# A change to a kernel

A Trainium2 kernel in raw Bass for eight cores. Each change is traced through the code before it is run; then its result is given, and at the end why.

## The inputs

From the reference program:

~~~python
kernel_name = 'mk_seq_postln_d1_jaxref_2048_7a1d29'
def setup_inputs(seed: int = 0):
    np.random.seed(seed)
    _w = jnp.asarray
    def _L0_attn_setup():
        import jax, jax.numpy as jnp
        import numpy as np
        B, T, D = (4, 2048, 2048)
        HS, NH, NG = (128, 16, 4)
        R = NH // NG
        key = jax.random.key(seed)
        ks = jax.random.split(key, 8)
        s = 0.02
        return {'x': jax.random.normal(ks[0], (B, T, D), dtype=jnp.float32), 'WQ': jax.random.normal(ks[1], (HS * NH, D), dtype=jnp.float32) * s, 'bQ': jax.random.normal(ks[2], (HS * NH,), dtype=jnp.float32) * s, 'WK': jax.random.normal(ks[3], (HS * NG, D), dtype=jnp.float32) * s, 'bK': jax.random.normal(ks[4], (HS * NG,), dtype=jnp.float32) * s, 'WV': jax.random.normal(ks[5], (HS * NG, D), dtype=jnp.float32) * s, 'bV': jax.random.normal(ks[6], (HS * NG,), dtype=jnp.float32) * s, 'proj': jax.random.normal(ks[7], (HS * NH, D), dtype=jnp.float32) * s}
    _L0_attn_in = _L0_attn_setup()
    def _L0_ffn_setup():
        import jax, jax.numpy as jnp
        import numpy as np
        B, S, H, I = (1, 64, 2048, 6144)
        def _quantized_matmul(x, w, scale):
            wq = w.astype(jnp.float8_e4m3fn).astype(x.dtype)
            y = jnp.einsum('bsi,io->bso', x, wq)
            return y * scale
        key = jax.random.key(seed)
        ks = jax.random.split(key, 7)
        return {'x': jax.random.normal(ks[0], (B, S, H), dtype=jnp.float32), 'gate_w': jax.random.normal(ks[1], (H, I), dtype=jnp.float32) * 0.02, 'up_w': jax.random.normal(ks[2], (H, I), dtype=jnp.float32) * 0.02, 'down_w': jax.random.normal(ks[3], (I, H), dtype=jnp.float32) * 0.02, 'gate_scale': jax.random.uniform(ks[4], (I,), dtype=jnp.float32, minval=0.5, maxval=1.5), 'up_scale': jax.random.uniform(ks[5], (I,), dtype=jnp.float32, minval=0.5, maxval=1.5), 'down_scale': jax.random.uniform(ks[6], (H,), dtype=jnp.float32, minval=0.5, maxval=1.5)}
    _L0_ffn_in = _L0_ffn_setup()
    _d = {
        "L0_attn_x": _L0_attn_in["x"],
        "L0_attn_WQ": _L0_attn_in["WQ"],
        "L0_attn_bQ": _L0_attn_in["bQ"],
        "L0_attn_WK": _L0_attn_in["WK"],
        "L0_attn_bK": _L0_attn_in["bK"],
        "L0_attn_WV": _L0_attn_in["WV"],
        "L0_attn_bV": _L0_attn_in["bV"],
        "L0_attn_proj": _L0_attn_in["proj"],
        "L0_ffn_gate_w": _L0_ffn_in["gate_w"],
        "L0_ffn_up_w": _L0_ffn_in["up_w"],
        "L0_ffn_down_w": _L0_ffn_in["down_w"],
        "L0_ffn_gate_scale": _L0_ffn_in["gate_scale"],
        "L0_ffn_up_scale": _L0_ffn_in["up_scale"],
        "L0_ffn_down_scale": _L0_ffn_in["down_scale"],
    }
    _x0 = _d["L0_attn_x"]
    _d["L0_attn_x"] = jax.random.normal(jax.random.fold_in(jax.random.key(seed), 1), (4, 2048, 2048), dtype=_x0.dtype)
    del _x0
    return _d
~~~

## The kernel

This version passes the check below. Parts that the changes do not touch are left out, as marked.

~~~python
import contextlib
import numpy as np
import ml_dtypes
import concourse.bass as bass
import concourse.mybir as mybir
from concourse.bass_utils import run_bass_kernel_spmd
from concourse.alu_op_type import AluOpType
AF = mybir.ActivationFunctionType
AX = mybir.AxisListType
F32 = mybir.dt.float32
BF16 = mybir.dt.bfloat16
I32 = mybir.dt.int32
ADD, SUB, MUL, MAXOP = AluOpType.add, AluOpType.subtract, AluOpType.mult, AluOpType.max
BAND, BOR = AluOpType.bitwise_and, AluOpType.bitwise_or
INV_SQRT_HS = 0.08838834764831845
B, T, D, I = 4, 2048, 2048, 6144
DC, IC, NQ, NTOK = D // 128, I // 128, 8, 1024
NCORES = 2 * B
CHUNKS = [[0, 3, 4, 7, 8, 11, 12, 15], [1, 2, 5, 6, 9, 10, 13, 14]]
EXT = [256 * (q + 1) for q in range(NQ)]
EXPBITS, HALFBIT = 0x7F800000, 0x00400000
SHIFT = float(2 ** 20)
MAGIC_MIN = 1.5 * 2.0 ** 14
PIECES = [(k, i, p) for i in range(2) for k in "gu" for p in range(2)]
NP_EARLY = len(PIECES)
STEP_P = []
# ... lines 27 to 33 left out
NPC = len(PIECES)
assert NPC == 288
ND_AT = [sum(1 for x in PIECES[:j + 1] if x[0] == "d") for j in range(NPC)]
PIECE = {x: j for j, x in enumerate(PIECES)}
NF0 = 42
SPILL = {x: j for j, x in enumerate((i, h) for i in range(IC) for h in range(2) if h or i >= NF0)}
NX = 96
KV_FIRST = {0: 0, 1: 16, 2: 64, 3: 80}
Q_FIRST = {0: 32, 1: 48}
SQN, XFN, WRN = 6, 4, 4
def phase_of(n):
    for sc, f in KV_FIRST.items():
        if f <= n < f + DC:
            return ("kv", sc, n - f)
    for h, f in Q_FIRST.items():
        if f <= n < f + DC:
            return ("q", h, n - f)
PHASES = [(0, "kv", 0, 0), (16, "kv", 1, 8), (32, "q", 0, 16), (48, "q", 1, 20), (64, "kv", 2, 24), (80, "kv", 3, 32)]
EVICT_AFTER = {f + DC - 1 + 5: (f, kind, k, e0) for f, kind, k, e0 in PHASES if f + DC - 1 + 5 < NX}
EVICT_END = PHASES[-1]
WQ_AT = {12 + (5 * w) // 4: w for w in range(DC)}
RND_A1 = {66: 1, 67: 1, 70: 1, 71: 1, 74: 1, 75: 1, 78: 1, 79: 1}
assert sum(RND_A1.values()) == NP_EARLY
NG = [(EXT[q] + 511) // 512 for q in range(NQ)]
GW = [[min(512, EXT[q] - 512 * g) for g in range(NG[q])] for q in range(NQ)]
G0 = [sum(NG[:q]) for q in range(NQ + 1)]
SCOL = [0, 512, 1024] + [0] * (NQ - 3)
GROUPS = [(q, g) for q in range(NQ) for g in range(NG[q])]
PROJ_AT = [0, 0, 2, 2, 0, 0, 0, 0]
SCORE_AT = [3, 4, 5, 6, 7, None, None, None]
def last_group(n):
    q, g = GROUPS[n]
    return g == NG[q] - 1
TURNS = [("p", *GROUPS[0]), ("p", *GROUPS[1])]
for _n, (_q, _g) in enumerate(GROUPS):
    if last_group(_n) and _q:
        TURNS.append(("z", _q - 1, -1))
    if _n + 2 < len(GROUPS):
        TURNS.append(("p", *GROUPS[_n + 2]))
TURNS.append(("z", NQ - 1, -1))
TURN = {x: j for j, x in enumerate(TURNS)}
def build_program():
    nc = bass.Bass("TRN2", target_bir_lowering=False)
    dram = lambda n, s, d, k="ExternalInput": nc.dram_tensor(n, s, d, kind=k).ap()
    x_seq_t = dram("x_seq_t", [D, T], F32)
    x_own_t = dram("x_own_t", [D, NTOK], F32)
    x_own = dram("x_own", [NQ, 128, D], F32)
# ... lines 81 to 100 left out
    BASE = 16512
    def at(n, kb, s, d):
        return nc.alloc_sbuf_tensor_at(n, s, d, offset=BASE + int(kb * 1024))
    def sem(n):
        return es.enter_context(nc.semaphore(n))
    BVI = at("BVI", 0, [128, 512], F32)
    QW = [at(f"QW{p}", 2 + 4 * p, [128, 1024], F32) for p in range(4)]
    QM = [at(f"QM{p}", 18 + 4 * p, [128, 1024], F32) for p in range(2)]
    WG = [at(f"WG{p}", 26 + 8 * p, [128, 2048], BF16) for p in range(2)]
    WU = [at(f"WU{p}", 30 + 8 * p, [128, 2048], BF16) for p in range(2)]
    KH = [at(f"KH{s}", 42 + 16 * s, [128, 2048], BF16) for s in range(4)]
    KL = [at(f"KL{s}", 46 + 16 * s, [128, 2048], BF16) for s in range(4)]
    VH = [at(f"VH{s}", 50 + 16 * s, [128, 2048], BF16) for s in range(4)]
    VL = [at(f"VL{s}", 54 + 16 * s, [128, 2048], BF16) for s in range(4)]
    WKR = [at(f"WKR{i}", 58 + 4 * i, [128, 512], F32) for i in range(WRN)]
    WVR = [at(f"WVR{i}", 60 + 4 * i, [128, 512], F32) for i in range(WRN)]
    WQH = at("WQH", 74, [128, DC * 512], BF16)
    WQL = at("WQL", 90, [128, DC * 512], BF16)
    WQX = [at("WQXa", 106, [128, 2048], F32), at("WQXb", 2, [128, 2048], F32)]
    WQT = at("WQT", 114, [128, 1024], F32)
    WQR = [at(f"WQR{i}", 118 + 2 * i, [128, 512], F32) for i in range(2)]
    QZ = at("QZ", 106, [128, 8 * 2 * 4 * 128], BF16)
    WKH = at("WKH", 122, [128, DC * 512], BF16)
    WKL = at("WKL", 138, [128, DC * 512], BF16)
    WVH = at("WVH", 154, [128, DC * 512], BF16)
    WVL = at("WVL", 170, [128, DC * 512], BF16)
    SQH = [at(f"SQH{i}", 186 + 2 * i, [128, 512], BF16) for i in range(SQN)]
    SQL = [at(f"SQL{i}", 187 + 2 * i, [128, 512], BF16) for i in range(SQN)]
    XF = [at(f"XF{i}", 198 + 2 * i, [128, 512], F32) for i in range(XFN)]
    PSH = at("PSH", 122, [128, 4 * D], BF16)
    PSL = at("PSL", 138, [128, 4 * D], BF16)
# ... lines 132 to 135 left out
    ZH = at("ZH", 180, [128, 512], BF16)
    ZL = at("ZL", 181, [128, 512], BF16)
    PT = [at(f"PT{i}", 182 + 2 * i, [128, 1024], BF16) for i in range(3)]
    MSK = [at(f"MSK{i}", 188 + i, [128, 512], BF16) for i in range(2)]
    PRJ = [at(f"PRJ{i}", (2, 10, 18, 198)[i], [128, D], F32) for i in range(4)]
    R = [at(f"R{i}", 154 + 8 * i, [128, D], F32) for i in range(2)]
    XNH = [at(f"XNH{i}", 170 + 8 * i, [128, D], BF16) for i in range(2)]
    XNL = [at(f"XNL{i}", 174 + 8 * i, [128, D], BF16) for i in range(2)]
    XO = [at(f"XO{i}", 190 + 8 * i, [128, D], F32) for i in range(2)]
    XT = [at(f"XT{i}", 42 + 32 * i, [128, 4, 2, DC, 128], BF16) for i in range(2)]
    GS = [at(f"GS{i}", 190 + 2 * i, [128, 512], F32) for i in range(2)]
    FF = [at(f"FF{i}", 194 + 2 * i, [128, 512], F32) for i in range(2)]
    FO = [at(f"FO{i}", 198 + 2 * i, [128, 1024], BF16) for i in range(2)]
    DO = [at(f"DO{i}", 202 + 2 * i, [128, 1024], BF16) for i in range(2)]
    F0 = [at(f"F0_{i}", 106 + 2 * i, [128, 1024], BF16) for i in range(NF0)]
    WD = [at(f"WD{i}", 2 + 4 * i, [128, 2048], BF16) for i in range(6)]
    DSC = at("DSC", 26, [128, D], F32)
    Y = [at(f"Y{i}", 42 + 8 * i, [128, D], F32) for i in range(4)]
    F0T = at("F0T", 106 + 2 * NF0, [128, 1024 * (IC - NF0)], BF16)
    F1 = [at(f"F1_{g}", (74 if g < 4 else 106) + 8 * g, [128, 4096], BF16) for g in range(12)]
    WDL = WD[0:2] + [at(f"WDL{i}", 106 + 4 * i, [128, 2048], BF16) for i in range(8)] + \
        [at(f"WDL{i}", 34 + 4 * (i - 8), [128, 2048], BF16) for i in range(8, 10)]
    TD = [at(f"TD{i}", 202 + 2 * i, [128, 512], F32) for i in range(2)]
    small = [BASE + 206 * 1024]
    def sm(n, cols, d=F32):
        t = nc.alloc_sbuf_tensor_at(n, [128, cols], d, offset=small[0])
        small[0] += -(-cols * (2 if d == BF16 else 4) // 32) * 32
        assert small[0] <= 229344
        return t
    IDB = sm("IDB", 128, BF16)
    GSC, USC = sm("GSC", IC), sm("USC", IC)
    BQR, BQ8, BQS, BK = sm("BQR", 16), sm("BQ8", 8), sm("BQS", 4), sm("BK", 4)
    NEGM = [sm(f"NEGM{i}", 1) for i in range(2)]
    RS = [sm(f"RS{i}", 4) for i in range(2)]
    RSUM = sm("RSUM", 1)
    RR = [sm(f"RR{i}", 1) for i in range(4)]
    STATS = sm("STATS", 96)
    MV, VE, SD, R0, T1, RSTD, NMR = [sm(n, 8) for n in ("MV", "VE", "SD", "R0", "T1", "RSTD", "NMR")]
    with contextlib.ExitStack() as st:
        PSA = st.enter_context(nc.psum_tensor("PSA", [128, 2048], F32))
        PSB = st.enter_context(nc.psum_tensor("PSB", [128, 2048], F32))
    with contextlib.ExitStack() as st:
        st.enter_context(nc.psum_tensor("PSA_again", [128, 2048], F32))
        TB = [st.enter_context(nc.psum_tensor(f"TB{i}", [128, 1024], BF16)) for i in range(4)]
    bank = [PSA[:, 512 * i:512 * (i + 1)] for i in range(4)] + [PSB[:, 512 * i:512 * (i + 1)] for i in range(4)]
# ... lines 181 to 191 left out
    s_wqa, s_wqr, s_wqh, s_wql = sem("wq_halved"), sem("wq_reduced"), sem("wq_hi"), sem("wq_lo")
    s_bk7, s_eh, s_el = sem("bank_summed"), sem("bank_hi"), sem("bank_lo")
    s_s, s_mx, s_ex, s_rr = sem("scores"), sem("max_ready"), sem("exp_done"), sem("rowsum_ready")
    s_ph, s_t, s_ev, s_pv = sem("p_split"), sem("pz_transposed"), sem("pzt_copied"), sem("pv_matmul")
    s_z, s_zh, s_zl = sem("z_scaled"), sem("z_hi"), sem("z_lo")
    s_pj = [sem(f"proj_in{p}") for p in range(4)]
    s_psh, s_psl = sem("proj_hi"), sem("proj_lo")
    s_xo = [sem(f"xo_in{p}") for p in range(2)]
    s_pm, s_ra, s_var, s_sd, s_rstd = sem("out_matmul"), sem("out_added"), sem("var_ready"), sem("std_ready"), sem("rstd_ready")
    s_nh, s_n1, s_nl = sem("xn_hi"), sem("xn_done"), sem("xn_lo")
    s_th = [sem(f"xn_hi_turned{p}") for p in range(2)]
# ... lines 203 to 207 left out
    s_gm, s_um, s_gs, s_f, s_fh, s_fl = sem("gate_matmul"), sem("up_matmul"), sem("silu_done"), sem("f_done"), sem("f_hi"), sem("f_lo")
# ... lines 209 to 213 left out
    def bank_done(e, f, kind, k, b):
        nb = 8 if kind == "kv" else 4
        if b == nb - 1:
            e.wait_ge(s_xd, f + DC)
        else:
            before = sum((7 if p[1] == "kv" else 3) for p in PHASES if p[0] < f)
            e.wait_ge(s_bk7, before + b + 1)
    def qz(q, hl, gg):
        o = ((q * 2 + hl) * 4 + gg) * 128
        return QZ[:, o:o + 128]
    def q_half(h, hl, oc):
        v = QZ[:].rearrange("p (q l g c) -> p q l g c", q=8, l=2, g=4)
        return v[:, 4 * h:4 * h + 4, hl, oc, :]
    def sy(e):
# ... lines 228 to 242 left out
        e.wait_ge(s_xd, NX - 4)
        for i in range(2):
            e.dma_start(out=MSK[i][:], in_=masks[i]).then_inc(s_msk, 16)
        e.wait_ge(s_psl, 4)
        e.dma_start(out=XO[1][:], in_=x_own[0]).then_inc(s_xo[1], 16)
        e.wait_ge(s_t, TURN["p", 7, 3] + 1)
        e.dma_start(out=XO[0][:], in_=x_own[1]).then_inc(s_xo[0], 16)
        for t in range(NQ):
            if t + 2 < NQ:
                e.wait_ge(s_ra, 4 * (t + 1))
                e.dma_start(out=XO[(t + 1) % 2][:], in_=x_own[t + 2]).then_inc(s_xo[(t + 1) % 2], 16)
            e.wait_ge(s_nh, t + 1)
            e.dma_start(out=XT[t // 4][:, t % 4, 0], in_=XNH[t % 2][:], transpose=True).then_inc(s_th[t % 2], 16)
            e.wait_ge(s_n1, t + 1)
            if t < 7:
                e.dma_start(out=sc_x1[t], in_=R[t % 2][:]).then_inc(s_x1o[t % 2], 16)
            e.wait_ge(s_nl, t + 1)
            e.dma_start(out=XT[t // 4][:, t % 4, 1], in_=XNL[t % 2][:], transpose=True).then_inc(s_tl[t % 2], 16)
        e.dma_start(out=sc_x1[7], in_=R[1][:]).then_inc(s_x1o[1], 16)
        for (i, h), m in SPILL.items():
            e.wait_ge(s_fl, 2 * i + h + 1)
            e.dma_start(out=sc_f[h, i], in_=FO[m % 2][:]).then_inc(s_fo[m % 2], 16)
            if i == 46 and h == 1:
# ... lines 266 to 268 left out
                for dk in range(6):
                    e.dma_start(out=WD[dk][:], in_=sc_d[dk]).then_inc(s_wd[dk], 16)
                e.wait_ge(s_um, 2 * 47)
                e.dma_start(out=DSC[:], in_=dscb).then_inc(s_ds, 16)
        for m in range(2):
            e.wait_ge(s_fo[m], 16 * (len(SPILL) // 2))
        e.dma_start(out=F0T[:].rearrange("p (i c) -> p i c", c=1024),
                    in_=sc_f[0, NF0:IC].rearrange("i p c -> p i c")).then_inc(s_f0, 16)
        for dk in range(6, 86):
            h, c, g = dk // 48, dk // 12 % 4, dk % 12
# ... lines 279 to 292 left out
                e.dma_start(out=WDL[dk - 62][:], in_=sc_d[dk - 26]).then_inc(s_wl3, 16)
        y_out(e, 1)
        e.wait_ge(s_yo, 16 * 11)
    def f1_load(e, g):
        e.dma_start(out=F1[g][:].rearrange("p (i c) -> p i c", c=1024),
                    in_=sc_f[1, 4 * g:4 * g + 4].rearrange("i p c -> p i c")).then_inc(s_f1[g], 16)
    def y_out(e, h):
        for t in range(4):
            if h and t == 3:
                for c in range(4):
                    sl = slice(c * 512, (c + 1) * 512)
                    e.wait_ge(s_yn, 8 + c)
                    e.dma_start(out=y[7][:, sl], in_=Y[3][:, sl]).then_inc(s_yo, 16)
            else:
                e.wait_ge(s_yn, 4 * h + t + 1)
                e.dma_start(out=y[4 * h + t], in_=Y[t][:]).then_inc(s_yo, 16)
    def gp(e):
# ... lines 310 to 316 left out
        def load(j):
            k, i, p = PIECES[j]
            src = {"g": wgate, "u": wup, "d": wdown}[k]
            e.dma_start(out=QW[j % 4][:], in_=src[i][:, p * 1024:(p + 1) * 1024]).then_inc(s_qw[j % 4], 16)
        e.wait_ge(s_wqa, DC)
        for j in range(4):
            load(j)
        for j in range(NP_EARLY):
            e.wait_ge(s_qd, j + 1)
            if j + 4 < NP_EARLY:
                load(j + 4)
        for r in range(4):
            for gg in range(4):
                src = proj[(gg + 4 * r) * 128:(gg + 4 * r + 1) * 128, :]
                if r == 0:
                    if gg == 3:
                        e.wait_ge(s_xl, NX)
                    e.dma_start(out=PRJ[gg][:], in_=src).then_inc(s_pj[gg], 16)
                else:
                    e.wait_ge(s_pj[gg], 16 * r)
                    e.dma_start(out=PRJ[gg][:], in_=src, accum_op=ADD).then_inc(s_pj[gg], 16)
        e.wait_ge(s_psl, 4)
        for j in range(NP_EARLY, NP_EARLY + 4):
            load(j)
        for j in range(NP_EARLY, NPC):
# ... lines 342 to 348 left out
    def ac(e):
        nv = [0]
        def shift(n, last):
            for j in range(nv[0], min(nv[0] + n, last)):
                e.wait_ge(s_qw[j % 4], 16 * (j // 4 + 1))
                if j >= 2:
                    e.wait_ge(s_qd, j - 1)
                e.activation(QM[j % 2][:], QW[j % 4][:], AF.Copy, bias=0.0, scale=SHIFT).then_inc(s_qv, 1)
            nv[0] = min(nv[0] + n, last)
        e.dma_start(out=XF[0][:], in_=x_seq_t[0:128, 0:512]).then_inc(s_xf[0], 16)
        e.wait_ge(s_zero, 1)
        e.activation(SD[:, 0:1], R0[:, 0:1], AF.Copy)
        for dst, src in ((IDB, eyeb), (BQR, bq), (BK, bk), (GSC, gsc), (USC, usc), (BVI, bvb)):
            e.dma_start(out=dst[:], in_=src).then_inc(s_const, 16)
        def evict_hi(f, kind, k, e0):
            if kind == "kv":
                for b in range(8):
                    bank_done(e, f, kind, k, b)
                    if b < 4:
                        e.activation(KH[k][:, b * 512:(b + 1) * 512], bank[b], AF.Identity,
                                     bias=BK[:, b:b + 1], scale=1.0).then_inc(s_eh, 1)
                    else:
                        e.activation(VH[k][:, (b - 4) * 512:(b - 3) * 512], bank[b], AF.Copy).then_inc(s_eh, 1)
            else:
                if k == 0:
                    e.wait_ge(s_bqs, 1)
                for oc in range(4):
                    bank_done(e, f, kind, k, oc)
                    e.activation(q_half(k, 0, oc), bank[4 * k + oc].rearrange("p (a b) -> p a b", b=128),
                                 AF.Identity, bias=BQS[:, oc:oc + 1], scale=1.0).then_inc(s_eh, 1)
        for n in range(NX):
            if n < DC and n:
                e.wait_ge(s_wr[n % WRN], 32 * (n // WRN + 1) - (16 if n % WRN == 0 else 0))
                e.activation(WKH[:, n * 512:(n + 1) * 512], WKR[n % WRN][:], AF.Copy)
                e.activation(WVH[:, n * 512:(n + 1) * 512], WVR[n % WRN][:], AF.Copy).then_inc(s_wh, 1)
            e.wait_ge(s_xf[n % XFN], 16 * (n // XFN + 1))
            if n >= SQN:
                e.wait_ge(s_xd, n - SQN + 1)
            e.activation(SQH[n % SQN][:], XF[n % XFN][:], AF.Copy).then_inc(s_xh, 1)
            if n == 0:
                e.wait_ge(s_wv0, 16)
                e.activation(WVH[:, 0:512], WVR[0][:], AF.Copy).then_inc(s_wh, 1)
            if n - 1 in WQ_AT:
                w = WQ_AT[n - 1]
                e.wait_ge(s_wqr, w + 1)
                e.activation(WQH[:, w * 512:(w + 1) * 512], WQR[w % 2][:], AF.Copy).then_inc(s_wqh, 1)
            if n in EVICT_AFTER:
                e.wait_ge(s_const, 96)
                evict_hi(*EVICT_AFTER[n])
            if n == 64:
                shift(1, NP_EARLY)
            if n in RND_A1:
                shift(1, NP_EARLY)
        evict_hi(*EVICT_END)
        def expo(q, g):
            if g == 0:
                e.wait_ge(s_mx, q + 1)
                if q >= 2:
                    e.wait_ge(s_ph, G0[q - 1])
                    e.wait_ge(s_rr, q - 1)
            w = GW[q][g]
            o = SCOL[q] + g * 512
            e.activation(P32[q % 2][:, g * 512:g * 512 + w], PSA[:, o:o + w], AF.Exp, bias=NEGM[q % 2][:],
                         scale=1.0, accum_out=RS[q % 2][:, g:g + 1]).then_inc(s_ex, 1)
        def pt_copy(q, g):
            n, j, w = G0[q] + g, TURN["p", q, g], GW[q][g]
            e.wait_ge(s_t, j + 1)
            if n >= 3:
                e.wait_ge(s_pv, n - 2)
            e.activation(PT[n % 3][:, 0:2 * w], TB[j % 2][:, 0:2 * w], AF.Copy).then_inc(s_ev, 1)
        def zt_copy(q):
            j = TURN["z", q, -1]
            e.wait_ge(s_t, j + 1)
            e.activation(QZ[:, q * 1024:(q + 1) * 1024], TB[j % 2][:], AF.Copy).then_inc(s_ev, 1)
        expo(0, 0)
        expo(1, 0)
        pt_copy(0, 0)
# ... lines 426 to 428 left out
        for q in range(NQ):
            x = SCORE_AT[q]
            for g in range(NG[q]):
                n = G0[q] + g
                if last_group(n) and q:
                    zt_copy(q - 1)
                if n + 2 < len(GROUPS):
                    pt_copy(*GROUPS[n + 2])
                if g == 0:
                    for gg in range(sum(PROJ_AT[:q]), sum(PROJ_AT[:q + 1])):
                        e.wait_ge(s_pj[gg], 64)
                        e.activation(PSH[:, gg * D:(gg + 1) * D], PRJ[gg][:], AF.Copy).then_inc(s_psh, 1)
                if x:
                    for k in range(NG[x]) if last_group(n) else ():
                        if k >= min(g, NG[x]):
                            expo(x, k)
                    if not last_group(n) and g < NG[x]:
                        expo(x, g)
            e.wait_ge(s_z, q + 1)
            e.activation(ZH[:], Z32[:], AF.Copy).then_inc(s_zh, 1)
        zt_copy(7)
        def norm(t):
            rs, nm = RSTD[:, t % 2:t % 2 + 1], NMR[:, t % 2:t % 2 + 1]
            e.wait_ge(s_rstd, t + 1)
            if t >= 2:
                e.wait_ge(s_th[t % 2], 16 * (t // 2))
            e.activation(XNH[t % 2][:], R[t % 2][:], AF.Identity, bias=nm, scale=rs).then_inc(s_nh, 1)
            e.activation(R[t % 2][:], R[t % 2][:], AF.Identity, bias=nm, scale=rs).then_inc(s_n1, 1)
# ... lines 457 to 459 left out
            norm(t)
        def silu(k):
            i, h = k // 2, k % 2
            e.wait_ge(s_gm, k + 1)
            if k >= 2:
                e.wait_ge(s_f, k - 1)
            e.activation(GS[h][:], bank[4 * (i % 2) + h], AF.Silu, scale=GSC[:, i:i + 1]).then_inc(s_gs, 1)
        def f_hi(k):
            i, h = k // 2, k % 2
            e.wait_ge(s_f, k + 1)
            m = SPILL.get((i, h))
            if m is not None and m >= 2:
                e.wait_ge(s_fo[m % 2], 16 * (m // 2))
            if k == 48:
                e.wait_ge(s_x1o[0], 64)
                e.wait_ge(s_x1o[1], 64)
            e.activation(f_slot(i, h)[:, 0:512], FF[h][:], AF.Copy).then_inc(s_fh, 1)
        e.wait_ge(s_psl, 4)
        shift(1, NPC)
        for i in range(IC + 1):
# ... lines 480 to 497 left out
    def f_slot(i, h):
        m = SPILL.get((i, h))
        return F0[i] if m is None else FO[m % 2]
    def dv(e):
        nr = [0]
        def rnd(n):
            for j in range(nr[0], nr[0] + n):
# ... lines 505 to 513 left out
                else:
                    out = (WG if k == "g" else WU)[i % 2][:, p * 1024:(p + 1) * 1024]
                    if i >= 2:
                        e.wait_ge(s_gm if k == "g" else s_um, 2 * (i - 1))
                e.tensor_scalar(mi, mi, EXPBITS, HALFBIT, BAND, BOR)
                e.drain()
                e.scalar_tensor_tensor(w[:], m[:], MAGIC_MIN, w[:], MAXOP, SUB)
# ... lines 521 to 523 left out
        def evict_lo(f, kind, k, e0):
            if kind == "kv":
                for b in range(8):
                    e.wait_ge(s_eh, e0 + b + 1)
                    if b < 4:
                        e.scalar_tensor_tensor(KL[k][:, b * 512:(b + 1) * 512], bank[b], BK[:, b:b + 1],
                                               KH[k][:, b * 512:(b + 1) * 512], ADD, SUB).then_inc(s_el, 1)
                    else:
                        o = (b - 4) * 512
                        e.tensor_tensor(VL[k][:, o:o + 512], bank[b], VH[k][:, o:o + 512], SUB).then_inc(s_el, 1)
            else:
                for oc in range(4):
                    e.wait_ge(s_eh, e0 + oc + 1)
                    e.scalar_tensor_tensor(q_half(k, 1, oc), bank[4 * k + oc].rearrange("p (a b) -> p a b", b=128),
                                           BQS[:, oc:oc + 1], q_half(k, 0, oc), ADD, SUB).then_inc(s_el, 1)
        def wq_lo(w):
            e.wait_ge(s_wqh, w + 1)
            e.tensor_tensor(WQL[:, w * 512:(w + 1) * 512], WQR[w % 2][:], WQH[:, w * 512:(w + 1) * 512], SUB
                            ).then_inc(s_wql, 1)
        e.memset(R0[:], 0.0).then_inc(s_zero, 1)
        for n in range(NX):
# ... lines 545 to 574 left out
            if n == 8:
# ... lines 576 to 578 left out
                e.drain()
                e.tensor_tensor(BQS[:], BQ8[:, 0:4], BQ8[:, 4:8], ADD).then_inc(s_bqs, 1)
                e.drain()
            if n in EVICT_AFTER:
# ... lines 583 to 586 left out
        def rowmax(q):
            e.wait_ge(s_s, q + 1)
            if q >= 2:
                e.wait_ge(s_ex, G0[q - 1])
            e.tensor_reduce(NEGM[q % 2][:], PSA[:, SCOL[q]:SCOL[q] + EXT[q]], AX.X, MAXOP, negate=True
                            ).then_inc(s_mx, 1)
        def p_split(q, first, end):
            for g in range(first, min(end, NG[q])):
                sl = slice(g * 512, g * 512 + GW[q][g])
                e.wait_ge(s_ex, G0[q] + g + 1)
                if q >= 2:
                    e.wait_ge(s_t, TURN["p", q - 2, min(g, NG[q - 2] - 1)] + 1)
                ph, pl = PHh[q % 2], PLl[q % 2]
                e.tensor_copy(ph[:, sl], P32[q % 2][:, sl])
                e.drain()
                e.tensor_tensor(pl[:, sl], P32[q % 2][:, sl], ph[:, sl], SUB).then_inc(s_ph, 1)
            if end < NG[q]:
                return
            e.tensor_reduce(RSUM[:], RS[q % 2][:, 0:NG[q]], AX.X, ADD)
            e.drain()
            e.reciprocal(RR[q % 4][:], RSUM[:])
            e.drain()
            e.tensor_single_scalar(RR[q % 4][:], RR[q % 4][:], INV_SQRT_HS, MUL).then_inc(s_rr, 1)
            e.drain()
        def proj_lo(gg):
            e.wait_ge(s_psh, gg + 1)
            sl = slice(gg * D, (gg + 1) * D)
            e.tensor_tensor(PSL[:, sl], PRJ[gg][:], PSH[:, sl], SUB).then_inc(s_psl, 1)
        rowmax(0)
        rowmax(1)
        p_split(0, 0, 4)
        rowmax(2)
        p_split(1, 0, 4)
        for q in range(NQ):
            for gg in range(sum(PROJ_AT[:q]), sum(PROJ_AT[:q + 1])):
                proj_lo(gg)
# ... lines 623 to 626 left out
            if q + 2 < NQ and NG[q + 2] > 3:
                p_split(q + 2, 3, 4)
            e.wait_ge(s_pv, G0[q + 1])
            if q:
                e.wait_ge(s_zh, q)
                e.wait_ge(s_zl, q)
            e.scalar_tensor_tensor(Z32[:], z_bank(q), RR[q % 4][:], BVI[:], MUL, ADD).then_inc(s_z, 1)
            e.drain()
            e.wait_ge(s_zh, q + 1)
            e.tensor_tensor(ZL[:], Z32[:], ZH[:], SUB).then_inc(s_zl, 1)
        def newton(c, done):
            cc = slice(c, c + 1)
# ... lines 639 to 649 left out
        def xn_lo(t):
            e.wait_ge(s_n1, t + 1)
            if t >= 2:
                e.wait_ge(s_tl[t % 2], 16 * (t // 2))
            e.tensor_tensor(XNL[t % 2][:], R[t % 2][:], XNH[t % 2][:], SUB).then_inc(s_nl, 1)
        for t in range(NQ):
            e.wait_ge(s_xo[(t + 1) % 2], 16 * (t // 2 + 1))
            if t >= 2:
                e.wait_ge(s_x1o[t % 2], 16 * (t // 2))
            for c in range(4):
                sl = slice(c * 512, (c + 1) * 512)
                e.wait_ge(s_pm, 4 * t + c + 1)
                e.tensor_tensor(R[t % 2][:, sl], bank[c], XO[(t + 1) % 2][:, sl], ADD).then_inc(s_ra, 1)
                e.drain()
                e.bn_stats(STATS[:, 6 * c:6 * c + 6], R[t % 2][:, sl])
                if c == 2 and t:
# ... lines 666 to 668 left out
            e.drain()
            e.tensor_single_scalar(VE[:, t % 2:t % 2 + 1], MV[:, 1:2], 1e-5, ADD).then_inc(s_var, 1)
            e.wait_ge(s_sd, t + 1)
            e.drain()
            newton(t % 2, s_rstd)
        xn_lo(7)
        for i in range(IC + 1):
            if i:
                for k in (2 * i - 2, 2 * i - 1):
                    h = k % 2
                    e.wait_ge(s_um, k + 1)
                    e.wait_ge(s_gs, k + 1)
                    if k >= 2:
                        e.wait_ge(s_fh, k - 1)
# ... lines 683 to 721 left out
    def d_bank(c):
        return 4 * (c % 2)
    def z_bank(q):
        return PSB[:, 1024 + 512 * (q % 2):1536 + 512 * (q % 2)]
    def pe(e):
        for n in range(NX):
# ... lines 728 to 738 left out
            if kind == "kv":
# ... lines 740 to 751 left out
                for ss in range(4):
# ... lines 753 to 758 left out
                    if ss == 3:
                        mm.then_inc(s_xd, 1)
                    elif sp:
                        mm.then_inc(s_bk7, 1)
            else:
                for oc in range(4):
# ... lines 765 to 771 left out
                    if oc == 3:
                        mm.then_inc(s_xd, 1)
                    elif sp:
                        mm.then_inc(s_bk7, 1)
        def scores(q):
            if q == 0:
                e.wait_ge(s_el, 36)
                e.wait_ge(s_const, 96)
                e.wait_ge(s_msk, 32)
            if q >= 3:
                e.wait_ge(s_ex, G0[2] if q == 3 else G0[q])
            for g in range(NG[q]):
                w, o = GW[q][g], SCOL[q] + 512 * g
                out = PSA[:, o:o + w]
                last = g == NG[q] - 1
                if q == 0:
                    e.wait_ge(s_el, 36)
                for oc in range(4):
                    kh, kl = KH[g][:, oc * 512:oc * 512 + w], KL[g][:, oc * 512:oc * 512 + w]
                    e.matmul(out, qz(q, 0, oc), kh, start=oc == 0, stop=False)
                    e.matmul(out, qz(q, 0, oc), kl, start=False, stop=False)
                    mm = e.matmul(out, qz(q, 1, oc), kh, start=False, stop=oc == 3 and not last)
                if last:
                    e.matmul(out, IDB[:], MSK[q % 2][:, 0:w], start=False, stop=True).then_inc(s_s, 1)
        def turn_free(j):
            if j >= 2:
                e.wait_ge(s_ev, j - 1)
        def p_transpose(q, g):
            n, j, w = G0[q] + g, TURN["p", q, g], GW[q][g]
            e.wait_ge(s_ph, n + 1)
            if n == 0:
                e.wait_ge(s_el, 40)
            turn_free(j)
            tb = TB[j % 2]
            for k, src in enumerate((PHh[q % 2], PLl[q % 2])):
                for b in range(w // 128):
                    mm = e.transpose(tb[:, k * w + b * 128:k * w + (b + 1) * 128],
                                     src[:, g * 512 + b * 128:g * 512 + (b + 1) * 128], IDB[:])
            mm.then_inc(s_t, 1)
        def values(q, g):
            n, w = G0[q] + g, GW[q][g]
            e.wait_ge(s_ev, TURN["p", q, g] + 1)
            if g == 0 and q >= 2:
                e.wait_ge(s_z, q - 1)
            nj = w // 128
            out = z_bank(q)
            for j in range(nj):
                ph, pl = PT[n % 3][:, j * 128:(j + 1) * 128], PT[n % 3][:, w + j * 128:w + (j + 1) * 128]
                vh, vl = VH[g][:, j * 512:(j + 1) * 512], VL[g][:, j * 512:(j + 1) * 512]
                e.matmul(out, ph, vh, start=g == 0 and j == 0, stop=False)
                e.matmul(out, ph, vl, start=False, stop=False)
                mm = e.matmul(out, pl, vh, start=False, stop=g == NG[q] - 1 and j == nj - 1)
            mm.then_inc(s_pv, 1)
        def z_transpose(q):
            j = TURN["z", q, -1]
            e.wait_ge(s_zl, q + 1)
            turn_free(j)
            tb = TB[j % 2]
            for k, src in enumerate((ZH, ZL)):
                for gg in range(4):
                    mm = e.transpose(tb[:, (k * 4 + gg) * 128:(k * 4 + gg + 1) * 128],
                                     src[:, gg * 128:(gg + 1) * 128], IDB[:])
            mm.then_inc(s_t, 1)
        scores(0)
        scores(1)
        scores(2)
        p_transpose(0, 0)
        p_transpose(1, 0)
        for n, (q, g) in enumerate(GROUPS):
            if last_group(n) and q:
                z_transpose(q - 1)
            values(q, g)
            if n + 2 < len(GROUPS):
                p_transpose(*GROUPS[n + 2])
            if g == 0 and SCORE_AT[q]:
                scores(SCORE_AT[q])
        def project(t, cols):
            e.wait_ge(s_ev, TURN["z", t, -1] + 1)
            if t == 0:
                e.wait_ge(s_psl, 4)
                e.wait_ge(s_ex, G0[8])
            for c in cols:
                if t:
                    e.wait_ge(s_ra, 4 * (t - 1) + c + 1)
                for gg in range(4):
                    zh, zl = qz(t, 0, gg), qz(t, 1, gg)
                    o = gg * D + c * 512
                    e.matmul(bank[c], zh, PSH[:, o:o + 512], start=gg == 0, stop=False)
                    e.matmul(bank[c], zh, PSL[:, o:o + 512], start=False, stop=False)
                    mm = e.matmul(bank[c], zl, PSH[:, o:o + 512], start=False, stop=gg == 3)
                mm.then_inc(s_pm, 1)
        for t in range(NQ):
            project(t, [0])
            if t == 0:
                z_transpose(7)
            project(t, [1, 2, 3])
        def gate_up(i, k, halves):
            wt = (WG, WU)[k][i % 2]
            e.wait_ge(s_qd, PIECE["gu"[k], i, 1] + 1)
            b = [bank[4 * (i % 2) + 2 * k + h].rearrange("p (a b) -> p a b", b=128) for h in range(2)]
            for h in halves:
                if i == 0:
                    e.wait_ge(s_ra, 28 + 2 * k + h + 1)
                    for p in range(2):
                        e.wait_ge(s_th[p], 32 * (h + 1))
                        e.wait_ge(s_tl[p], 32 * (h + 1))
                elif i == 1:
                    e.wait_ge(s_ev, len(TURNS))
                    e.wait_ge(s_z, NQ)
                elif i >= 2:
                    e.wait_ge((s_gs, s_f)[k], 2 * (i - 2) + h + 1)
            for d in range(DC):
                w = wt[:, d * 128:(d + 1) * 128]
                for h in halves:
                    e.matmul(b[h], w, XT[h][:, :, 0, d, :], start=d == 0, stop=False)
                    mm = e.matmul(b[h], w, XT[h][:, :, 1, d, :], start=False, stop=d == DC - 1)
                    if d == DC - 1:
                        mm.then_inc((s_gm, s_um)[k], 1)
        gate_up(0, 0, [0])
        gate_up(0, 1, [0])
        gate_up(0, 0, [1])
        gate_up(0, 1, [1])
        for i in range(1, IC):
            gate_up(i, 0, [0, 1])
            gate_up(i, 1, [0, 1])
        def last_chunk(b0):
            for t in range(4):
                for i in range(IC):
                    g, ii = i // 4, i % 4
                    if t == 0 and ii == 0:
                        if g < 2:
                            e.wait_ge(s_wd[g], 16 * 15)
                        elif g == 2:
                            e.wait_ge(s_wl3, 160)
                    w = WDL[g][:, ii * 512:(ii + 1) * 512]
                    o = ii * 1024 + t * 128
                    e.matmul(bank[b0 + t], F1[g][:, o:o + 128], w, start=i == 0, stop=False)
                    mm = e.matmul(bank[b0 + t], F1[g][:, o + 512:o + 640], w, start=False, stop=i == IC - 1)
                mm.then_inc(s_dt, 1)
        for h in range(2):
            for c in range(4):
# ... lines 913 to 955 left out
    def by_column(w):
        return w.reshape(DC, 128, IC, 128).transpose(2, 1, 0, 3).reshape(IC, 128, 2048)
# ... lines 958 to 979 left out
    for core in range(NCORES):
# ... lines 981 to 990 left out
def assemble_output(results):
    Y = np.zeros((B, T, D), dtype=np.float32)
    for core, res in enumerate(results):
        b, m = core // 2, core % 2
        yc = np.asarray(res["y"]).reshape(NQ, 128, D)
        for lq, j in enumerate(CHUNKS[m]):
            Y[b, j * 128:(j + 1) * 128] = yc[lq]
    return Y
# ... lines 999 to 1015 left out
~~~

## The check

Each version is built for the chip and then run in the instruction-level simulator with its race detector on. The run must end, and the outputs must be finite and agree with the reference within bounds. A version can fail by a data race, a semaphore race, a deadlock, NaN or inf, wrong values, a read of memory that it has not written, or a refusal by the build. The simulator fills memory that was never written with NaN and refuses most reads of bytes that still belong to an earlier tile. The race detector takes semaphore waits and drains, with what follows from them, as order. Queue order serves between TensorE's matmuls and transposes, except in the row-tile case below; on another engine it does not order a compute instruction's write after an earlier compute instruction's read, whatever the distance. It also counts as data races, when nothing orders them, two engines on one PSUM bank and 32-partition quadrant, reads included; two matmuls from different row tiles of one tiling mode into one bank and quadrant; and two Pool instructions in which different Q7 cores both read or both write the same 16 partitions, the cores being counted from each operand's start partition. A wait on an engine's compute instruction covers its earlier compute instructions. Most reads of SBUF or PSUM bytes last written under another tensor's name are refused, padding included.

## Change 1, to the kernel above

~~~diff
--- before.py
+++ after.py
@@ -1,4 +1,5 @@
 import contextlib
+import itertools
 import numpy as np
 import ml_dtypes
 import concourse.bass as bass
@@ -52,7 +53,7 @@
 EVICT_AFTER = {f + DC - 1 + 5: (f, kind, k, e0) for f, kind, k, e0 in PHASES if f + DC - 1 + 5 < NX}
 EVICT_END = PHASES[-1]
 WQ_AT = {12 + (5 * w) // 4: w for w in range(DC)}
-RND_A1 = {66: 1, 67: 1, 70: 1, 71: 1, 74: 1, 75: 1, 78: 1, 79: 1}
+RND_A1 = {41: 1, 44: 1, 47: 1, 50: 1, 55: 1, 58: 1, 61: 1, 64: 1}
 assert sum(RND_A1.values()) == NP_EARLY
 NG = [(EXT[q] + 511) // 512 for q in range(NQ)]
 GW = [[min(512, EXT[q] - 512 * g) for g in range(NG[q])] for q in range(NQ)]
@@ -64,14 +65,9 @@
 def last_group(n):
     q, g = GROUPS[n]
     return g == NG[q] - 1
-TURNS = [("p", *GROUPS[0]), ("p", *GROUPS[1])]
-for _n, (_q, _g) in enumerate(GROUPS):
-    if last_group(_n) and _q:
-        TURNS.append(("z", _q - 1, -1))
-    if _n + 2 < len(GROUPS):
-        TURNS.append(("p", *GROUPS[_n + 2]))
-TURNS.append(("z", NQ - 1, -1))
-TURN = {x: j for j, x in enumerate(TURNS)}
+XO_AT = [(0, 0), (1, 0), (2, 0), (3, 0), (4, 0), (3, 1), (4, 1), (3, 2)]
+def gu_at(i, h):
+    return 1 + (i + 2 * h if i < 2 else 2 * i + h)
 def build_program():
     nc = bass.Bass("TRN2", target_bir_lowering=False)
     dram = lambda n, s, d, k="ExternalInput": nc.dram_tensor(n, s, d, kind=k).ap()
@@ -141,7 +137,7 @@
     R = [at(f"R{i}", 154 + 8 * i, [128, D], F32) for i in range(2)]
     XNH = [at(f"XNH{i}", 170 + 8 * i, [128, D], BF16) for i in range(2)]
     XNL = [at(f"XNL{i}", 174 + 8 * i, [128, D], BF16) for i in range(2)]
-    XO = [at(f"XO{i}", 190 + 8 * i, [128, D], F32) for i in range(2)]
+    XO = [at(f"XO{i}", (2, 10, 18, 198, 190)[i], [128, D], F32) for i in range(5)]
     XT = [at(f"XT{i}", 42 + 32 * i, [128, 4, 2, DC, 128], BF16) for i in range(2)]
     GS = [at(f"GS{i}", 190 + 2 * i, [128, 512], F32) for i in range(2)]
     FF = [at(f"FF{i}", 194 + 2 * i, [128, 512], F32) for i in range(2)]
@@ -192,11 +188,11 @@
     s_wqa, s_wqr, s_wqh, s_wql = sem("wq_halved"), sem("wq_reduced"), sem("wq_hi"), sem("wq_lo")
     s_bk7, s_eh, s_el = sem("bank_summed"), sem("bank_hi"), sem("bank_lo")
     s_s, s_mx, s_ex, s_rr = sem("scores"), sem("max_ready"), sem("exp_done"), sem("rowsum_ready")
-    s_ph, s_t, s_ev, s_pv = sem("p_split"), sem("pz_transposed"), sem("pzt_copied"), sem("pv_matmul")
-    s_z, s_zh, s_zl = sem("z_scaled"), sem("z_hi"), sem("z_lo")
+    s_ph, s_t, s_ev, s_pv = sem("p_split"), sem("p_transposed"), sem("pt_copied"), sem("pv_matmul")
+    s_z, s_zh, s_zl, s_zd = sem("z_scaled"), sem("z_hi"), sem("z_lo"), sem("z_turned")
     s_pj = [sem(f"proj_in{p}") for p in range(4)]
     s_psh, s_psl = sem("proj_hi"), sem("proj_lo")
-    s_xo = [sem(f"xo_in{p}") for p in range(2)]
+    s_xo = [sem(f"xo_in{p}") for p in range(5)]
     s_pm, s_ra, s_var, s_sd, s_rstd = sem("out_matmul"), sem("out_added"), sem("var_ready"), sem("std_ready"), sem("rstd_ready")
     s_nh, s_n1, s_nl = sem("xn_hi"), sem("xn_done"), sem("xn_lo")
     s_th = [sem(f"xn_hi_turned{p}") for p in range(2)]
@@ -243,14 +239,19 @@
         e.wait_ge(s_xd, NX - 4)
         for i in range(2):
             e.dma_start(out=MSK[i][:], in_=masks[i]).then_inc(s_msk, 16)
-        e.wait_ge(s_psl, 4)
-        e.dma_start(out=XO[1][:], in_=x_own[0]).then_inc(s_xo[1], 16)
-        e.wait_ge(s_t, TURN["p", 7, 3] + 1)
-        e.dma_start(out=XO[0][:], in_=x_own[1]).then_inc(s_xo[0], 16)
+        for q in range(NQ):
+            z_turn(e, q)
+            if q == 1:
+                xo_load(e, 0, s_psl, 1)
+                xo_load(e, 1, s_psl, 2)
+            if q == 2:
+                xo_load(e, 2, s_psl, 3)
+                xo_load(e, 3, s_psl, 4)
+            if q == 6:
+                xo_load(e, 4, s_t, len(GROUPS))
         for t in range(NQ):
-            if t + 2 < NQ:
-                e.wait_ge(s_ra, 4 * (t + 1))
-                e.dma_start(out=XO[(t + 1) % 2][:], in_=x_own[t + 2]).then_inc(s_xo[(t + 1) % 2], 16)
+            if 3 <= t < 6:
+                xo_load(e, t + 2, s_ra, 4 * (t + 1))
             e.wait_ge(s_nh, t + 1)
             e.dma_start(out=XT[t // 4][:, t % 4, 0], in_=XNH[t % 2][:], transpose=True).then_inc(s_th[t % 2], 16)
             e.wait_ge(s_n1, t + 1)
@@ -293,6 +294,16 @@
                 e.dma_start(out=WDL[dk - 62][:], in_=sc_d[dk - 26]).then_inc(s_wl3, 16)
         y_out(e, 1)
         e.wait_ge(s_yo, 16 * 11)
+    def z_turn(e, q):
+        e.wait_ge(s_zl, q + 1)
+        for hl, src in enumerate((ZH, ZL)):
+            o = (q * 2 + hl) * 512
+            e.dma_start(out=QZ[:, o:o + 512].rearrange("p (j c) -> p j c", c=128), in_=src[:], transpose=True
+                        ).then_inc(s_zd, 16)
+    def xo_load(e, t, free, n):
+        e.wait_ge(free, n)
+        b = XO_AT[t][0]
+        e.dma_start(out=XO[b][:], in_=x_own[t]).then_inc(s_xo[b], 16)
     def f1_load(e, g):
         e.dma_start(out=F1[g][:].rearrange("p (i c) -> p i c", c=1024),
                     in_=sc_f[1, 4 * g:4 * g + 4].rearrange("i p c -> p i c")).then_inc(s_f1[g], 16)
@@ -325,8 +336,8 @@
             e.wait_ge(s_qd, j + 1)
             if j + 4 < NP_EARLY:
                 load(j + 4)
-        for r in range(4):
-            for gg in range(4):
+        for group in ((0, 1, 2), (3,)):
+            for r, gg in itertools.product(range(4), group):
                 src = proj[(gg + 4 * r) * 128:(gg + 4 * r + 1) * 128, :]
                 if r == 0:
                     if gg == 3:
@@ -335,7 +346,7 @@
                 else:
                     e.wait_ge(s_pj[gg], 16 * r)
                     e.dma_start(out=PRJ[gg][:], in_=src, accum_op=ADD).then_inc(s_pj[gg], 16)
-        e.wait_ge(s_psl, 4)
+        e.wait_ge(s_ra, 12)
         for j in range(NP_EARLY, NP_EARLY + 4):
             load(j)
         for j in range(NP_EARLY, NPC):
@@ -395,7 +406,7 @@
             if n in EVICT_AFTER:
                 e.wait_ge(s_const, 96)
                 evict_hi(*EVICT_AFTER[n])
-            if n == 64:
+            if n == 38:
                 shift(1, NP_EARLY)
             if n in RND_A1:
                 shift(1, NP_EARLY)
@@ -411,15 +422,11 @@
             e.activation(P32[q % 2][:, g * 512:g * 512 + w], PSA[:, o:o + w], AF.Exp, bias=NEGM[q % 2][:],
                          scale=1.0, accum_out=RS[q % 2][:, g:g + 1]).then_inc(s_ex, 1)
         def pt_copy(q, g):
-            n, j, w = G0[q] + g, TURN["p", q, g], GW[q][g]
-            e.wait_ge(s_t, j + 1)
+            n, w = G0[q] + g, GW[q][g]
+            e.wait_ge(s_t, n + 1)
             if n >= 3:
                 e.wait_ge(s_pv, n - 2)
-            e.activation(PT[n % 3][:, 0:2 * w], TB[j % 2][:, 0:2 * w], AF.Copy).then_inc(s_ev, 1)
-        def zt_copy(q):
-            j = TURN["z", q, -1]
-            e.wait_ge(s_t, j + 1)
-            e.activation(QZ[:, q * 1024:(q + 1) * 1024], TB[j % 2][:], AF.Copy).then_inc(s_ev, 1)
+            e.activation(PT[n % 3][:, 0:2 * w], TB[n % 2][:, 0:2 * w], AF.Copy).then_inc(s_ev, 1)
         expo(0, 0)
         expo(1, 0)
         pt_copy(0, 0)
@@ -430,8 +437,6 @@
             x = SCORE_AT[q]
             for g in range(NG[q]):
                 n = G0[q] + g
-                if last_group(n) and q:
-                    zt_copy(q - 1)
                 if n + 2 < len(GROUPS):
                     pt_copy(*GROUPS[n + 2])
                 if g == 0:
@@ -445,11 +450,14 @@
                     if not last_group(n) and g < NG[x]:
                         expo(x, g)
             e.wait_ge(s_z, q + 1)
+            if q:
+                e.wait_ge(s_zd, 32 * q)
             e.activation(ZH[:], Z32[:], AF.Copy).then_inc(s_zh, 1)
-        zt_copy(7)
         def norm(t):
             rs, nm = RSTD[:, t % 2:t % 2 + 1], NMR[:, t % 2:t % 2 + 1]
             e.wait_ge(s_rstd, t + 1)
+            if t == 1:
+                e.wait_ge(s_zd, 32 * NQ)
             if t >= 2:
                 e.wait_ge(s_th[t % 2], 16 * (t // 2))
             e.activation(XNH[t % 2][:], R[t % 2][:], AF.Identity, bias=nm, scale=rs).then_inc(s_nh, 1)
@@ -460,7 +468,7 @@
             norm(t)
         def silu(k):
             i, h = k // 2, k % 2
-            e.wait_ge(s_gm, k + 1)
+            e.wait_ge(s_gm, gu_at(i, h))
             if k >= 2:
                 e.wait_ge(s_f, k - 1)
             e.activation(GS[h][:], bank[4 * (i % 2) + h], AF.Silu, scale=GSC[:, i:i + 1]).then_inc(s_gs, 1)
@@ -514,7 +522,7 @@
                 else:
                     out = (WG if k == "g" else WU)[i % 2][:, p * 1024:(p + 1) * 1024]
                     if i >= 2:
-                        e.wait_ge(s_gm if k == "g" else s_um, 2 * (i - 1))
+                        e.wait_ge(s_gm if k == "g" else s_um, gu_at(i - 2, 1))
                 e.tensor_scalar(mi, mi, EXPBITS, HALFBIT, BAND, BOR)
                 e.drain()
                 e.scalar_tensor_tensor(w[:], m[:], MAGIC_MIN, w[:], MAXOP, SUB)
@@ -595,7 +603,7 @@
                 sl = slice(g * 512, g * 512 + GW[q][g])
                 e.wait_ge(s_ex, G0[q] + g + 1)
                 if q >= 2:
-                    e.wait_ge(s_t, TURN["p", q - 2, min(g, NG[q - 2] - 1)] + 1)
+                    e.wait_ge(s_t, G0[q - 2] + min(g, NG[q - 2] - 1) + 1)
                 ph, pl = PHh[q % 2], PLl[q % 2]
                 e.tensor_copy(ph[:, sl], P32[q % 2][:, sl])
                 e.drain()
@@ -615,8 +623,8 @@
         rowmax(0)
         rowmax(1)
         p_split(0, 0, 4)
+        p_split(1, 0, 4)
         rowmax(2)
-        p_split(1, 0, 4)
         for q in range(NQ):
             for gg in range(sum(PROJ_AT[:q]), sum(PROJ_AT[:q + 1])):
                 proj_lo(gg)
@@ -653,13 +661,14 @@
                 e.wait_ge(s_tl[t % 2], 16 * (t // 2))
             e.tensor_tensor(XNL[t % 2][:], R[t % 2][:], XNH[t % 2][:], SUB).then_inc(s_nl, 1)
         for t in range(NQ):
-            e.wait_ge(s_xo[(t + 1) % 2], 16 * (t // 2 + 1))
+            xb, xn = XO_AT[t]
+            e.wait_ge(s_xo[xb], 16 * (xn + 1))
             if t >= 2:
                 e.wait_ge(s_x1o[t % 2], 16 * (t // 2))
             for c in range(4):
                 sl = slice(c * 512, (c + 1) * 512)
                 e.wait_ge(s_pm, 4 * t + c + 1)
-                e.tensor_tensor(R[t % 2][:, sl], bank[c], XO[(t + 1) % 2][:, sl], ADD).then_inc(s_ra, 1)
+                e.tensor_tensor(R[t % 2][:, sl], bank[c], XO[xb][:, sl], ADD).then_inc(s_ra, 1)
                 e.drain()
                 e.bn_stats(STATS[:, 6 * c:6 * c + 6], R[t % 2][:, sl])
                 if c == 2 and t:
@@ -676,7 +685,7 @@
             if i:
                 for k in (2 * i - 2, 2 * i - 1):
                     h = k % 2
-                    e.wait_ge(s_um, k + 1)
+                    e.wait_ge(s_um, gu_at(i - 1, h))
                     e.wait_ge(s_gs, k + 1)
                     if k >= 2:
                         e.wait_ge(s_fh, k - 1)
@@ -778,9 +787,11 @@
                 e.wait_ge(s_el, 36)
                 e.wait_ge(s_const, 96)
                 e.wait_ge(s_msk, 32)
-            if q >= 3:
-                e.wait_ge(s_ex, G0[2] if q == 3 else G0[q])
             for g in range(NG[q]):
+                if q == 3:
+                    e.wait_ge(s_ex, g + 1)
+                elif q > 3:
+                    e.wait_ge(s_ex, G0[q - 1] + min(g, NG[q - 1] - 1) + 1)
                 w, o = GW[q][g], SCOL[q] + 512 * g
                 out = PSA[:, o:o + w]
                 last = g == NG[q] - 1
@@ -793,16 +804,14 @@
                     mm = e.matmul(out, qz(q, 1, oc), kh, start=False, stop=oc == 3 and not last)
                 if last:
                     e.matmul(out, IDB[:], MSK[q % 2][:, 0:w], start=False, stop=True).then_inc(s_s, 1)
-        def turn_free(j):
-            if j >= 2:
-                e.wait_ge(s_ev, j - 1)
         def p_transpose(q, g):
-            n, j, w = G0[q] + g, TURN["p", q, g], GW[q][g]
+            n, w = G0[q] + g, GW[q][g]
             e.wait_ge(s_ph, n + 1)
             if n == 0:
                 e.wait_ge(s_el, 40)
-            turn_free(j)
-            tb = TB[j % 2]
+            if n >= 2:
+                e.wait_ge(s_ev, n - 1)
+            tb = TB[n % 2]
             for k, src in enumerate((PHh[q % 2], PLl[q % 2])):
                 for b in range(w // 128):
                     mm = e.transpose(tb[:, k * w + b * 128:k * w + (b + 1) * 128],
@@ -810,7 +819,7 @@
             mm.then_inc(s_t, 1)
         def values(q, g):
             n, w = G0[q] + g, GW[q][g]
-            e.wait_ge(s_ev, TURN["p", q, g] + 1)
+            e.wait_ge(s_ev, n + 1)
             if g == 0 and q >= 2:
                 e.wait_ge(s_z, q - 1)
             nj = w // 128
@@ -822,31 +831,19 @@
                 e.matmul(out, ph, vl, start=False, stop=False)
                 mm = e.matmul(out, pl, vh, start=False, stop=g == NG[q] - 1 and j == nj - 1)
             mm.then_inc(s_pv, 1)
-        def z_transpose(q):
-            j = TURN["z", q, -1]
-            e.wait_ge(s_zl, q + 1)
-            turn_free(j)
-            tb = TB[j % 2]
-            for k, src in enumerate((ZH, ZL)):
-                for gg in range(4):
-                    mm = e.transpose(tb[:, (k * 4 + gg) * 128:(k * 4 + gg + 1) * 128],
-                                     src[:, gg * 128:(gg + 1) * 128], IDB[:])
-            mm.then_inc(s_t, 1)
         scores(0)
         scores(1)
         scores(2)
         p_transpose(0, 0)
         p_transpose(1, 0)
         for n, (q, g) in enumerate(GROUPS):
-            if last_group(n) and q:
-                z_transpose(q - 1)
             values(q, g)
             if n + 2 < len(GROUPS):
                 p_transpose(*GROUPS[n + 2])
             if g == 0 and SCORE_AT[q]:
                 scores(SCORE_AT[q])
         def project(t, cols):
-            e.wait_ge(s_ev, TURN["z", t, -1] + 1)
+            e.wait_ge(s_zd, 32 * (t + 1))
             if t == 0:
                 e.wait_ge(s_psl, 4)
                 e.wait_ge(s_ex, G0[8])
@@ -861,10 +858,7 @@
                     mm = e.matmul(bank[c], zl, PSH[:, o:o + 512], start=False, stop=gg == 3)
                 mm.then_inc(s_pm, 1)
         for t in range(NQ):
-            project(t, [0])
-            if t == 0:
-                z_transpose(7)
-            project(t, [1, 2, 3])
+            project(t, range(4))
         def gate_up(i, k, halves):
             wt = (WG, WU)[k][i % 2]
             e.wait_ge(s_qd, PIECE["gu"[k], i, 1] + 1)
@@ -876,7 +870,7 @@
                         e.wait_ge(s_th[p], 32 * (h + 1))
                         e.wait_ge(s_tl[p], 32 * (h + 1))
                 elif i == 1:
-                    e.wait_ge(s_ev, len(TURNS))
+                    e.wait_ge(s_ev, len(GROUPS))
                     e.wait_ge(s_z, NQ)
                 elif i >= 2:
                     e.wait_ge((s_gs, s_f)[k], 2 * (i - 2) + h + 1)
@@ -887,11 +881,9 @@
                     mm = e.matmul(b[h], w, XT[h][:, :, 1, d, :], start=False, stop=d == DC - 1)
                     if d == DC - 1:
                         mm.then_inc((s_gm, s_um)[k], 1)
-        gate_up(0, 0, [0])
-        gate_up(0, 1, [0])
-        gate_up(0, 0, [1])
-        gate_up(0, 1, [1])
-        for i in range(1, IC):
+        for h, i, k in itertools.product(range(2), range(2), range(2)):
+            gate_up(i, k, [h])
+        for i in range(2, IC):
             gate_up(i, 0, [0, 1])
             gate_up(i, 1, [0, 1])
         def last_chunk(b0):
~~~

### Trace

1. Hunks in order.
- `RND_A1` moves to steps 41 to 64, and the first `shift` moves from n = 64 to n = 38 (QW, QM, WG, WU).
- `TURNS`/`TURN` are replaced by plain group numbers for `s_t`, `s_ev` and TB. `XO_AT` and `gu_at` are new.
- XO grows from two to five buffers at 2, 10, 18, 198 and 190 KiB, with five `s_xo`. `s_zd` is new.
- SP gains `z_turn` (DMA transpose of ZH/ZL into QZ) and `xo_load`.
- gp loads PRJ 0 to 2 first, then 3. The later weight loads wait on `s_ra` 12.
- ACT loses `zt_copy` and gains `s_zd` waits before ZH and in `norm(1)`.
- `silu`, `rnd` and the DVE f loop count through `gu_at`.
- DVE runs `p_split(1)` before `rowmax(2)`.
- PE waits on `s_ex` per score group, loses `z_transpose`, and runs gate/up by h, i, k for i < 2.

2. Early rounding. Can ACT and DVE block each other? ACT shifts piece 0 at 38, 1 at 41, 2 at 44, and so on to 7 at 61; at 64 the cap leaves nothing. Shift j needs `s_qd` j-1: at 44 that is 1. `rnd` is partly left out, as are the loop lines that call it; with RND_A1 as its schedule, piece 0 is rounded at 41, needing `s_qv` 1 from step 38. Piece 7 comes at 64. No cycle appears.

3. Bytes 2 to 42 KiB at those steps: QW 2-18, QM 18-26, WG/WU 26-42. The other early user is WQXb (2-10), and gp still holds `e.wait_ge(s_wqa, DC)` before loading QW. The last WQ piece is taken at ACT step 31, so 38 is later. KH starts at 42. Nothing printed uses 18-42 then.

4. PRJ order. `product(range(4), group)` gives r outer. Each accumulate keeps `e.wait_ge(s_pj[gg], 16 * r)`, and gg = 3 keeps the `s_xl` wait. PRJ[0..2] lie on QW and QM, whose last readers are covered by `s_qd` 8.

5. XO over PRJ. XO[0] at 2 needs PRJ[0] finished: `s_psl` 1 is `proj_lo(0)`, which itself waited for the PSH copy. XO[1], XO[2] and XO[3] take 2, 3 and 4. XO[4] (190-198) waits `s_t` 20, all p transposes, the same point as the old load there. The definitions of P32, PH, PL and Z32 are left out.
Trips: x 5 into XO[3] after `s_ra` 16, x 6 into XO[4] after 20, x 7 into XO[3] after 24. These follow the reads of t = 3, 4, 5. The DVE waits 16*(xn+1) agree.

6. What next writes the XO bytes? QW (2-18) reloads after `s_ra` 12, past t = 0, 1, 2. QM (18-26) is written by ACT only after such a load's `s_qw`. GS (190-194) follows `s_gm` 1, and PE had `s_ra` 29, beyond t = 6's 28. FF is written by DVE after an `s_um` wait, behind `s_ra` 31. FO (198-202) follows `s_f`, incremented by DVE after t = 7. DO (202-206), if written by DVE, stands behind the `e.drain()` after each addition.

7. Does SP deadlock? After `z_turn(1)` it stops for `s_psl` 1 and 2, made in DVE's q = 2 from ACT's q = 2 copies. ACT reaches q = 2 after ZH(1), which needs `s_zd` 32, from `z_turn(0)`. After `z_turn(2)` it needs `s_psl` 4 in q = 3; ACT's ZH(2) needs 64, already issued. After `z_turn(6)` it needs `s_t` 20; transpose 19 needs copy 17, made at ACT's n = 15. All precede the stop. In the norm loop, SP at t = 5 waits `s_ra` 24, while DVE t = 5 needs only t = 3's `s_x1o` and t = 2's `s_tl`.

8. ZH/ZL and QZ. `z_turn(q)` waits `s_zl` q+1, and DVE made it after `s_zh` q+1, so both sources are ready. ACT waits `s_zd` 32q before rewriting ZH. DVE writes ZL(q) after `s_zh` q+1, so it inherits that wait. The Trainium skill's DMA page warns that DMAs sharing a semaphore can fill each other's count; here `z_turn(q)` cannot issue until 32q is full, so each wait at 32(t+1) means all landed.
Layout: `o = (q*2+hl)*512`, with 4 blocks of 128, equals `qz`'s offset. The view has the form of the XT transposes, [128, j, 128]. The target bytes were last read by `scores(q)`, before `values(q)` raised `s_pv`, then `s_z`, then `s_zl`.

9. Are two transposing streams in flight? The DMA page calls that silent corruption across streams. Every printed transpose is issued by SP, one stream. 2-byte data, 128 partitions and an SBUF destination meet its limits.

10. ZH and ZL at 180-182 lie under XNH[1] (178-182). `norm(1)` waits `s_zd` 256. XNL[1] (182-186) lies on PT; its writer DVE had waited on all of `s_pv`. XNH[0] begins at 170, clear of ZH.

11. TB by n. NG = 1,1,2,2,3,3,4,4, total 20. Transpose n waits `s_ev` n-1, so copy n-2 of the same bank is done. `values` waits n+1. TB[0], TB[1] are banks 4, 5; `z_bank` is 6, 7. `p_split(q)` waits for transposes of q-2, G0[q-2]+g+1, with the clamp at its last group.

12. Scores. q = 3: group 0 waits `s_ex` 1 (bank 0), group 1 waits 2 (bank 1). q = 4: 5, 6, 6; bank 2 was last read by q = 2, `s_ex` 4. q = 6: the last is G0[5]+3 = 12, and bank 3 is free since q = 2. q = 7: 13 to 16. Group g reads bank g, and `rowmax` precedes every `expo` through `s_mx`. Each final wait equals the former one, so no new cycle.

13. DVE reorder: `p_split(1)` needs `s_ex` 2 and `expo(1,0)` needs `s_mx` 2, both before `rowmax(2)`. Some ACT lines there are left out, yet `expo(2,…)` needs only `s_mx` 3, with `s_ph` 1 and `s_rr` 1.

14. Gate/up counts: order (0,h0),(1,h0),(0,h1),(1,h1) gives 1,2,3,4, and `gu_at` gives 1, 2, 3, 4. From i = 2, 5 and 6. WG[0] is rewritten after 3, the last use of i = 0. `2 * 47` is still i = 46's last. Banks 4*(i%2)+2k+h are distinct; i = 1 waits `s_ev` 20 and `s_z` 8. XT[1] is waited at i = 0, h = 1, before i = 1, h = 1.

15. Weighing: no fault found. The riskiest new access is the transpose DMA reading ZH/ZL beside their rewriting; `e.wait_ge(s_zd, 32 * q)` closes it. What remains is left-out lines, such as DVE's use of RND_A1. The forecast is a pass.

Verdict before the run: it passes the check (chance of passing: 84 in 100).

### Result

The version passed the check.

## Why change 1 passed

A near version failed with a data race:

~~~text
RaceCondition: Single-core race (core 0)
WRITE(XNH1_129) without proper synchronization with prior op READ(ZH_115) that updates z_turned to 240, but this WRITE only waited on z_turned >= 224. The prior op is SDMA packets on HWDGE queue of SP (qSPDynamicHW) engines 0,1,2,3,4,5,6,7,8,9,10,11,12,13,14,15 (#147 on engine 0).
Prior Instruction I-20259 :  SP DmaTransposeAnt out=[dt.bfloat16@QZ_85_set+7168:[[8192, 128], [128, 4], [1, 128]]] in=[dt.bfloat16@ZH_115_set:[[512, 128], [1, 512]]] tile_src_rows=16 tile_src_cols=128  update:S[z_turned]+=16
[cut]
~~~

From that version to this one:

~~~diff
--- before.py
+++ after.py
@@ -457,4 +457,6 @@
             rs, nm = RSTD[:, t % 2:t % 2 + 1], NMR[:, t % 2:t % 2 + 1]
             e.wait_ge(s_rstd, t + 1)
+            if t == 1:
+                e.wait_ge(s_zd, 32 * NQ)
             if t >= 2:
                 e.wait_ge(s_th[t % 2], 16 * (t // 2))
~~~

The place that the near version breaks is the reuse of ZH's bytes. ZH (180-181) and ZL (181-182) lie inside XNH1 (178-182). Before the change, ACT ran `zt_copy(7)` ahead of `norm`, so PE's reads of ZH and ZL were finished before ACT wrote there. The change removes that call and makes SP's DMA transpose in `z_turn` the reader.

What keeps it right is `if t == 1: e.wait_ge(s_zd, 32 * NQ)` in `norm`: 256 counts both transposes of all eight q.

The near version lacks only that wait, and its message names the pair: the XNH1 write against the ZH read that brings `z_turned` to 240. The read's target is QZ+7168, which is q = 7, hl = 0: (7*2+0)*512. The write had waited only for 224, the `32 * q` wait before ZH at q = 7. The other route, `s_rstd` 2, rests on `project(1)`, which needs 64. The race rule is the checker's: a wait at 224 does not cover a read that ends at 240. The Trainium skill's DMA page says the same of the chip: only the full increment shows that a DMA is done.

Earlier overwrites of ZH are held by `e.wait_ge(s_zd, 32 * q)`.

The trace in hindsight. The forecast was right. Step 10 decided it: it found the overlap and the 256 wait. Step 15 ranks the ZH/ZL rewrite and names `32 * q`, which gives 224 at most; the line that the near run proves is `32 * NQ`.

Step 7 is false in "needs only t = 3's `s_x1o` and t = 2's `s_tl`": DVE at t = 5 also waits for `s_xo[3]` at 32, loaded by SP at t = 3, so no cycle follows. Step 12 is false in "bank 2 was last read by q = 2, `s_ex` 4": bank 2 is q = 2's group 0, count 3; 4 belongs to bank 3. Its "Group g reads bank g" also fails for q = 1 (bank 1) and q = 2 (banks 2 and 3), by SCOL; it holds for the later q that the waits serve.

Steps 2, 5, 7 and 13 lean on left-out lines (`rnd`, buffer definitions, where `xn_lo` is called, early ACT order). The pass settles these in the simulator; the chip is not run.

To carry over. When a copy on the writing engine is replaced by a DMA, list what that copy's wait also protected, and check that each later write over the DMA's source, under any name, waits for the last DMA's full count.
